# A change to a kernel

A Trainium2 kernel in raw Bass for eight cores. Each change is traced through the code before it is run; then its result is given, and at the end why.

## The inputs

From the reference program:

~~~python
kernel_name = 'mk_seq_postln_d1_jaxref_1024_d42590'
def setup_inputs(seed: int = 0):
    np.random.seed(seed)
    _w = jnp.asarray
    def _L0_attn_setup():
        import jax, jax.numpy as jnp
        import numpy as np
        NUM_HEADS = 16
        NEG = -1000000000.0
        def _split_heads(t, h):
            *lead, s, hd = t.shape
            return jnp.swapaxes(t.reshape(*lead, s, h, hd // h), -3, -2)
        key = jax.random.key(seed)
        ks = jax.random.split(key, 5)
        B, S, D = (4, 2048, 1024)
        scale = 1.0 / np.sqrt(D)
        return {'x': jax.random.normal(ks[0], (B, S, D), dtype=jnp.float32), 'WQ': jax.random.normal(ks[1], (D, D), dtype=jnp.float32) * scale, 'WK': jax.random.normal(ks[2], (D, D), dtype=jnp.float32) * scale, 'WV': jax.random.normal(ks[3], (D, D), dtype=jnp.float32) * scale, 'WO': jax.random.normal(ks[4], (D, D), dtype=jnp.float32) * scale}
    _L0_attn_in = _L0_attn_setup()
    def _L0_ffn_setup():
        import jax, jax.numpy as jnp
        import numpy as np
        EPS_RMS = 1e-06
        EPS_ACT = 1e-05
        def simple_rms_norm(x):
            ms = jnp.mean(jnp.square(x), axis=-1, keepdims=True)
            return x * jax.lax.rsqrt(ms + EPS_RMS)
        def activation_quant(x):
            absmax = jnp.max(jnp.abs(jax.lax.stop_gradient(x)), axis=-1, keepdims=True)
            scale = 127.0 / jnp.clip(absmax, EPS_ACT, None)
            q = jnp.clip(jnp.round(x * scale), -128.0, 127.0) / scale
            return x + jax.lax.stop_gradient(q - x)
        key = jax.random.key(seed)
        k1, k2, k3 = jax.random.split(key, 3)
        B, S, D_IN, D_OUT = (8, 8192, 1024, 1024)
        x = jax.random.normal(k1, (B, S, D_IN), dtype=jnp.float32)
        w_int8 = jax.random.randint(k2, (D_OUT, D_IN), -128, 128, dtype=jnp.int32)
        weight_scale = jnp.float32(127.0 / 0.06)
        bias = jax.random.normal(k3, (D_OUT,), dtype=jnp.float32) * 0.01
        return {'x': x, 'w_int8': w_int8, 'weight_scale': weight_scale, 'bias': bias}
    _L0_ffn_in = _L0_ffn_setup()
    _d = {
        "L0_attn_x": _L0_attn_in["x"],
        "L0_attn_WQ": _L0_attn_in["WQ"],
        "L0_attn_WK": _L0_attn_in["WK"],
        "L0_attn_WV": _L0_attn_in["WV"],
        "L0_attn_WO": _L0_attn_in["WO"],
        "L0_ffn_w_int8": _L0_ffn_in["w_int8"],
        "L0_ffn_weight_scale": _L0_ffn_in["weight_scale"],
        "L0_ffn_bias": _L0_ffn_in["bias"],
    }
    _x0 = _d["L0_attn_x"]
    _d["L0_attn_x"] = jax.random.normal(jax.random.fold_in(jax.random.key(seed), 1), (16, 2048, 1024), dtype=_x0.dtype)
    del _x0
    return _d
~~~

## The kernel

This version passes the check below.

~~~python
import numpy as np
from contextlib import ExitStack
import concourse.bass as bass
import concourse.mybir as mybir
from concourse.bass_utils import run_bass_kernel_spmd
F32 = mybir.dt.float32
F16 = mybir.dt.float16
BF16 = mybir.dt.bfloat16
I32 = mybir.dt.int32
AF = mybir.ActivationFunctionType
ALU = mybir.AluOpType
AX = mybir.AxisListType
NCORE = 8
BPC = 2
S = 2048
D = 1024
EXP_SHIFT = -15.0
RNE = 1536.0
NCH = 8
NZ = 4
VS = 66
BASE = 16512
SIZES = (("wq", 16384), ("wk", 16384), ("wv", 16384), ("wo", 16384),
         ("w8", 16384), ("kt", 32768), ("vx", 33792), ("xt", 8192),
         ("qo", 16384), ("pt", 8192), ("os", 2048), ("z", 4096 * NZ),
         ("q16", 2048), ("qt8", 4096), ("bias", 4096), ("mask", 256),
         ("iot", 512), ("sm", 1024))
OFF = {}
_o = BASE
for _n, _s in SIZES:
    OFF[_n] = _o
    _o += _s
assert _o <= 229344, _o
class Filler:
    def __init__(self, name, ns, ready, pieces, done):
        self.name = name
        self.ns = ns
        self.ready = ready
        self.pieces = pieces
        self.done = done
def build_nc():
    nc = bass.Bass("TRN2", target_bir_lowering=False)
    x_h = nc.dram_tensor("x", [BPC, S, D], F32, kind="ExternalInput")
    xt_h = nc.dram_tensor("xt", [BPC, D, S], F32, kind="ExternalInput")
    wq_h = nc.dram_tensor("wqt", [D, D], F32, kind="ExternalInput")
    wk_h = nc.dram_tensor("wkt", [D, D], F32, kind="ExternalInput")
    wv_h = nc.dram_tensor("wvt", [D, D], F32, kind="ExternalInput")
    wo_h = nc.dram_tensor("wot", [D, D], F32, kind="ExternalInput")
    w8_h = nc.dram_tensor("w8t", [D, D], I32, kind="ExternalInput")
    ws_h = nc.dram_tensor("wsc", [1, 1], F32, kind="ExternalInput")
    bias_h = nc.dram_tensor("bias", [1, D], F32, kind="ExternalInput")
    y_h = nc.dram_tensor("y", [BPC, S, D], F32, kind="ExternalOutput")
    with ExitStack() as ctx:
        e = ctx.enter_context
        def at(name, shape, dtype, key, skip=0):
            return nc.alloc_sbuf_tensor_at(name, shape, dtype,
                                           offset=OFF[key] + skip)
        WQ = at("WQ", [128, 8192], BF16, "wq")
        WK = at("WK", [128, 8192], BF16, "wk")
        WV = at("WV", [128, 8192], BF16, "wv")
        WO = at("WO", [128, 8192], BF16, "wo")
        W8 = at("W8", [128, 8192], BF16, "w8")
        KT = at("KT", [128, 16384], BF16, "kt")
        VX = at("VX", [128, 16 * 16 * VS], BF16, "vx")
        XT0 = at("XT0", [128, 4096], BF16, "vx", 12 * 16 * VS * 2)
        XT1 = at("XT1", [128, 4096], BF16, "xt")
        QO = at("QO", [128, 8192], BF16, "qo")
        PT = at("PT", [128, 4096], BF16, "pt")
        OS = at("OS", [128, 1024], BF16, "os")
        Z = at("Z", [128, NZ * 1024], F32, "z")
        Q16 = at("Q16", [128, 1024], F16, "q16")
        QB = at("QB", [128, 1024], BF16, "q16")
        O6 = at("O6", [128, 1024], BF16, "q16")
        QT8 = at("QT8", [128, 2048], BF16, "qt8")
        BIAS = at("BIAS", [128, 1024], F32, "bias")
        MASK = at("MASK", [128, 128], BF16, "mask")
        IOT = at("IOT", [128, 128], I32, "iot")
        SM = at("SM", [128, 256], F32, "sm")
        EB = SM[:, 160:161]
        WS127 = SM[:, 161:162]
        WSB = SM[:, 162:163]
        NHALF = SM[:, 164:166]
        RINV = SM[:, 168:184]
        ps = e(nc.psum_tensor("ps", [128, 4096], F32))
        sem = {k: e(nc.semaphore("sem_" + k)) for k in
               ("t", "v", "s", "m", "x0a", "x0b", "xt", "xv", "wo", "w8", "cb", "bi")}
        for j in range(4):
            sem["wk%d" % j] = e(nc.semaphore("sem_wk%d" % j))
            sem["wq%d" % j] = e(nc.semaphore("sem_wq%d" % j))
        for j in range(2):
            sem["wv%d" % j] = e(nc.semaphore("sem_wv%d" % j))
        for j in range(8):
            sem["ot%d" % j] = e(nc.semaphore("sem_ot%d" % j))
        sem["tr"] = e(nc.semaphore("sem_tr"))
        for j in range(NZ):
            sem["xl%d" % j] = e(nc.semaphore("sem_xl%d" % j))
            sem["ys%d" % j] = e(nc.semaphore("sem_ys%d" % j))
        block = e(nc.Block())
        ops = {k: [] for k in ("t", "v", "s", "g", "y")}
        count = {k: 0 for k in sem}
        known = {k: {} for k in ops}
        def emit(engine, fn):
            ops[engine].append(fn)
        def bump(key, n=1):
            count[key] += n
            return (key, count[key])
        def wait(engine, *toks):
            for key, val in toks:
                if known[engine].get(key, 0) >= val:
                    continue
                known[engine][key] = val
                emit(engine, lambda eng, s=sem[key], val=val:
                     eng.wait_ge(s, val))
        def ap(t, off, *dims):
            return bass.AP(t, off, [list(d) for d in dims])
        def wslice(w_h, W, c0, c1, key):
            def f(eng):
                src = ap(w_h, c0, (D, 128), (128 * D, 8), (1, c1 - c0))
                dst = ap(W, c0, (8192, 128), (1024, 8), (1, c1 - c0))
                eng.dma_start(dst, src).then_inc(sem[key], 16)
            emit("g", f)
            return bump(key, 16)
        def xt_load(dst_t, g, k0, k1, key):
            b, qc = g // 4, g % 4
            def f(eng):
                src = ap(xt_h, b * D * S + k0 * 128 * S + qc * 512,
                         (S, 128), (128 * S, k1 - k0), (1, 512))
                dst = ap(dst_t, k0 * 512, (4096, 128), (512, k1 - k0),
                         (1, 512))
                eng.dma_start(dst, src).then_inc(sem[key], 16)
            emit("g", f)
            return bump(key, 16)
        tok_xt = {}
        tok_w = {}
        x0a = xt_load(XT0, 0, 0, 4, "x0a")
        tok_w["k", 0] = wslice(wk_h, WK, 0, 256, "wk0")
        x0b = xt_load(XT0, 0, 4, 8, "x0b")
        tok_w["q", 0] = wslice(wq_h, WQ, 0, 256, "wq0")
        tok_xt[0] = (x0a, x0b)
        for j in range(1, 4):
            tok_w["k", j] = wslice(wk_h, WK, 256 * j, 256 * j + 256,
                                   "wk%d" % j)
            tok_w["q", j] = wslice(wq_h, WQ, 256 * j, 256 * j + 256,
                                   "wq%d" % j)
        for j in range(2):
            tok_w["v", j] = wslice(wv_h, WV, 512 * j, 512 * j + 512,
                                   "wv%d" % j)
        tok_xt[1] = (xt_load(XT1, 1, 0, 8, "xt"),)
        tok_w["o"] = wslice(wo_h, WO, 0, 1024, "wo")
        tok_w["8"] = wslice(w8_h, W8, 0, 1024, "w8")
        def f(eng):
            eng.iota(IOT[:, :], [[1, 128]],
                     channel_multiplier=-1).then_inc(sem["m"], 1)
        emit("g", f)
        tok_iota = bump("m")
        def f(eng):
            eng.dma_start(WSB, ap(ws_h, 0, (0, 128), (1, 1))
                          ).then_inc(sem["cb"], 16)
        emit("y", f)
        tok_cb = bump("cb", 16)
        def f(eng):
            eng.memset(EB, EXP_SHIFT)
            eng.memset(NHALF, -0.5)
            eng.memset(ap(VX, 64, (256 * VS, 128), (VS, 12 * 16), (1, 1)),
                       1.0).then_inc(sem["v"], 1)
        emit("v", f)
        tok_const = bump("v")
        wait("v", tok_cb, tok_iota)
        def f(eng):
            eng.tensor_single_scalar(MASK[:, :], IOT[:, :], 0.0, ALU.is_ge)
            eng.tensor_scalar(WS127, WSB, 1.0 / 127.0, None,
                              ALU.mult).then_inc(sem["v"], 1)
        consts_fn = f
        ops["v"], vhead = [], ops["v"]
        st = {"now": 0.0, "debt": 0.0, "evac": 0, "open": None, "dve": 0.0,
              "hold": 0.0}
        timed = []
        bg = []
        def later(ns, fn):
            timed.append((st["now"] + ns, len(timed), fn))
        def spend(ns):
            st["now"] += ns
            while True:
                due = [x for x in timed if x[0] <= st["now"]]
                if not due:
                    break
                x = min(due)
                timed.remove(x)
                x[2]()
            while (bg and st["now"] >= st["hold"]
                   and (st["dve"] <= st["now"] or len(bg) > 12)):
                cost, fn = bg.pop(0)
                dve_load(cost)
                fn()
        def dve_load(ns):
            st["dve"] = max(st["dve"], st["now"] - 800.0) + ns
        bank_free = {0: (), 1: ()}
        bank_time = {0: -1.0, 1: -1.0}
        main = []
        def bank_of(n):
            return ps[:, 3072 + n * 512:3072 + n * 512 + 512]
        def take(lst):
            for k, fl in enumerate(lst):
                if fl.ready():
                    return lst.pop(k)
            return None
        def open_bank(fl):
            held = st["open"][1] if st["open"] is not None else None
            n = min((k for k in (0, 1) if k != held),
                    key=lambda k: bank_time[k])
            wait("t", *bank_free[n])
            return [fl, n, list(fl.pieces(n))]
        def issue(cur):
            fl, n, pieces = cur
            ns, fn = pieces.pop(0)
            fn()
            st["now"] += ns
            if not pieces:
                bank_free[n] = (fl.done(n),)
                bank_time[n] = st["now"]
                if cur is st["open"]:
                    st["open"] = None
            spend(0.0)
            return ns
        def step():
            if st["open"] is None:
                fl = take(main)
                if fl is None:
                    return 0.0
                st["open"] = open_bank(fl)
            return issue(st["open"])
        def fill(budget):
            st["debt"] += budget
            while st["debt"] > 200.0:
                ns = step()
                if ns == 0.0:
                    st["debt"] = 0.0
                    break
                st["debt"] -= ns
        def left():
            n = sum(fl.ns for fl in main)
            if st["open"] is not None:
                n += sum(p[0] for p in st["open"][2])
            return n
        def force(name):
            if st["open"] is not None and st["open"][0].name == name:
                while st["open"] is not None:
                    step()
            for fl in main:
                if fl.name == name:
                    main.remove(fl)
                    cur = open_bank(fl)
                    while cur[2]:
                        issue(cur)
                    return
        def eight(n, lhs, rhs, toks):
            out = bank_of(n)
            def piece(p):
                def go():
                    if p == 0:
                        wait("t", *toks())
                    def f(eng):
                        for kk in (2 * p, 2 * p + 1):
                            mm = eng.matmul(out, lhs(kk), rhs(kk),
                                            start=(kk == 0), stop=(kk == 7),
                                            skip_group_check=True)
                        if p == 3:
                            mm.then_inc(sem["t"], 1)
                    emit("t", f)
                    if p == 3:
                        bump("t")
                return go
            return [(432.0, piece(p)) for p in range(4)]
        def t_tok():
            return ("t", count["t"])
        def evac_engine(g):
            qc = g % 4
            st["evac"] += 1
            i = st["evac"]
            if g < 0:
                return "s" if i % 2 else "v"
            if qc == 0:
                return "s"
            if qc == 1:
                return "s" if i % 2 else "v"
            return "v"
        def copy_out(engine, dst, src, key):
            if engine == "s":
                emit("s", lambda eng: eng.copy(dst, src).then_inc(
                    sem["s"], 1))
            else:
                dve_load(750.0)
                emit("v", lambda eng: eng.tensor_copy(dst, src).then_inc(
                    sem["v"], 1))
            return bump(engine)
        tok_q, tok_k, tok_v = {}, {}, {}
        state = {"g": -1}
        in_v = (0, 2, 5)
        def xt_of(g):
            return XT0 if g in in_v else XT1
        def proj_filler(which, g, i):
            W = WQ if which == "q" else WK
            X = xt_of(g)
            def pieces(n):
                return eight(
                    n,
                    lambda kk: W[:, kk * 1024 + i * 128:
                                 kk * 1024 + i * 128 + 128],
                    lambda kk: X[:, kk * 512:kk * 512 + 512],
                    lambda: (tok_w[which, i // 2],) + tok_xt[g])
            def done(n):
                en = evac_engine(state["g"])
                if which == "q":
                    sl = (g * 8 + i) % 16
                    dst = QO[:, sl * 512:sl * 512 + 512]
                else:
                    c0 = i * 2048 + (g % 4) * 512
                    dst = KT[:, c0:c0 + 512]
                wait(en, t_tok())
                tok = copy_out(en, dst, bank_of(n), en)
                (tok_q if which == "q" else tok_k)[g, i] = tok
                proj_left[g] -= 1
                if proj_left[g] == 0:
                    later(2500.0, lambda: next_xt(g, t))
                t = t_tok()
                return tok
            def ready():
                if g not in xt_there:
                    return False
                if which == "q" and g >= 2:
                    return wo_left.get(g - 2, 8) == 0
                if which == "k" and g == 4:
                    return state["s_done"].get(3, -1) >= i
                return True
            return Filler((which, g, i), 1728.0, ready, pieces, done)
        def v_filler(g, r, dc):
            X = xt_of(g)
            def pieces(n):
                return eight(
                    n,
                    lambda kk: X[:, kk * 512 + r * 128:
                                 kk * 512 + r * 128 + 128],
                    lambda kk: WV[:, kk * 1024 + dc * 512:
                                  kk * 1024 + dc * 512 + 512],
                    lambda: (tok_w["v", dc],) + tok_xt[g])
            def done(n):
                en = evac_engine(state["g"])
                row = (g % 4) * 4 + r
                dst = ap(VX, row * 16 * VS + dc * 8 * VS, (256 * VS, 128),
                         (VS, 8), (1, 64))
                src = ap(ps, 3072 + n * 512, (4096, 128), (64, 8),
                         (1, 64))
                wait(en, t_tok())
                tok = copy_out(en, dst, src, en)
                tok_v[g, r, dc] = tok
                proj_left[g] -= 1
                t = t_tok()
                if proj_left[g] == 0:
                    later(2500.0, lambda: next_xt(g, t))
                return tok
            def ready():
                if g not in xt_there:
                    return False
                if g == 4:
                    return state["o_done"].get(3, -1) >= dc * 4 + 3
                return True
            return Filler(("v", g, r, dc), 1728.0, ready, pieces, done)
        proj_left = {g: 24 for g in range(NCH)}
        xt_there = {0, 1}
        def next_xt(g, t):
            if g in (2, 5):
                wait("v", t)
                emit("v", lambda eng: eng.memset(
                    ap(VX, 12 * 16 * VS + 64, (256 * VS, 128),
                       (VS, 4 * 16), (1, 1)), 1.0).then_inc(sem["v"], 1))
                tok_ones[g // 4] = bump("v")
            nxt = {0: 2, 1: 3, 3: 4, 4: 6, 6: 7}.get(g)
            if nxt is not None:
                wait("g", t)
                tok_xt[nxt] = (xt_load(xt_of(nxt), nxt, 0, 8,
                                       "xv" if nxt in in_v else "xt"),)
                later(12000.0, lambda: xt_there.add(nxt))
        tok_ones = {}
        def xt5_load(t):
            wait("g", t)
            tok_xt[5] = (xt_load(XT0, 5, 0, 8, "xv"),)
            later(12000.0, lambda: xt_there.add(5))
        subs = [(g, 0, 4) for g in range(NCH - 1)]
        subs += [(NCH - 1, 0, 2), (NCH - 1, 2, 1), (NCH - 1, 3, 1)]
        units = []
        for su, (g, q0, nq) in enumerate(subs):
            first_k = 4 * (g % 4) + q0
            for hp in range(8):
                if nq == 4:
                    kinds = ["d0", "d1", "d2"] + list(range(first_k))
                elif nq == 2:
                    kinds = ["e"] + list(range(0, first_k, 2))
                else:
                    kinds = ["f"] + list(range(first_k % 4, first_k, 4))
                for kd in kinds:
                    units.append((su, hp, kd))
        tok_exp, tok_pv, tok_mask = {}, {}, {}
        tok_oe, tok_ot = {}, {}
        def s_matmuls(u):
            su, hp, kd = units[u]
            g, q0, nq = subs[su]
            k0 = 4 * (g % 4) + q0
            if nq == 1:
                keys = ([k0] + list(range(k0 % 4)) if kd == "f"
                        else list(range(kd, kd + 4)))
                return [(k, j * 128, q0 * 128, 128)
                        for j, k in enumerate(keys)]
            if nq == 2:
                if kd == "e":
                    return [(k0, 0, q0 * 128, 256),
                            (k0 + 1, 256, q0 * 128 + 128, 128)]
                return [(kd, 0, q0 * 128, 256), (kd + 1, 256, q0 * 128, 256)]
            if kd == "d0":
                return [(k0, 0, 0, 512)]
            if kd == "d1":
                return [(k0 + 1, 128, 128, 384), (k0 + 3, 0, 384, 128)]
            if kd == "d2":
                return [(k0 + 2, 256, 256, 256)]
            return [(kd, 0, 0, 512)]
        def emit_s(u):
            su, hp, kd = units[u]
            g = subs[su][0]
            b = g // 4
            if u >= 2:
                st["now"] = max(st["now"], exp_end[u - 2] + 100.0)
            force(("q", g, hp))
            force(("k", g, hp))
            mm = s_matmuls(u)
            wait("t", tok_q[g, hp],
                 *[tok_k[b * 4 + k // 4, hp] for k, _, _, _ in mm])
            if u >= 2:
                wait("t", tok_exp[u - 2])
            else:
                wait("t", tok_const)
            sl = (g * 8 + hp) % 16
            def f(eng):
                for k, c0, q0, n in mm:
                    for s_ in range(2):
                        p0 = 64 * s_
                        last = eng.matmul(
                            ps[:, (u % 2) * 1024 + s_ * 512 + c0:
                               (u % 2) * 1024 + s_ * 512 + c0 + n],
                            KT[p0:p0 + 64, hp * 2048 + k * 128:
                               hp * 2048 + k * 128 + 128],
                            QO[p0:p0 + 64, sl * 512 + q0:
                               sl * 512 + q0 + n],
                            start=True, stop=True, skip_group_check=True)
                last.then_inc(sem["t"], 1)
            emit("t", f)
            tok = bump("t")
            if u + 1 == len(units) or units[u + 1][1] != hp:
                state["s_done"][su] = hp
            wait("s", tok)
            if u >= 4:
                wait("s", tok_pv[u - 4])
            elif u == 0:
                wait("s", tok_const)
            pt0 = (u % 4) * 1024
            s0 = (u % 2) * 1024
            if kd in ("d2", "e", "f"):
                c0, nc_ = {"d2": (256, 256), "e": (0, 384),
                           "f": (0, 128 * len(mm))}[kd]
                dst = ap(PT, pt0 + c0, (4096, 128), (512, 2), (1, nc_))
                src = ap(ps, s0 + c0, (4096, 128), (512, 2), (1, nc_))
            else:
                dst = PT[:, pt0:pt0 + 1024]
                src = ps[:, s0:s0 + 1024]
            emit("s", lambda eng: eng.activation(
                dst, src, AF.Exp, bias=EB, scale=0.125
            ).then_inc(sem["s"], 1))
            tok_exp[u] = bump("s")
            cols = sum(n for _, _, _, n in mm)
            exp_end[u] = (max(exp_end.get(u - 1, 0.0), st["now"] + 600.0)
                          + 60.0 + 1.97 * cols)
            if kd in ("d0", "d1", "d2", "e", "f"):
                wait("g", tok_exp[u], tok_consts2[0])
                m0, step_, nb = {"d0": (0, 128, 1), "d1": (0, 128, 2),
                                 "d2": (256, 128, 1), "e": (0, 256, 2),
                                 "f": (0, 128, 1)}[kd]
                blk = ap(PT, pt0 + m0, (4096, 128), (512, 2), (step_, nb),
                         (1, 128))
                msk = ap(MASK, 0, (128, 128), (0, 2), (0, nb), (1, 128))
                emit("g", lambda eng: eng.tensor_tensor(
                    blk, blk, msk, ALU.mult).then_inc(sem["m"], 1))
                tok_mask[u] = bump("m")
            spend(100.0 + 216.0)
        def pv_lists(u):
            su, hp, kd = units[u]
            g, q0, nq = subs[su]
            k0 = 4 * (g % 4) + q0
            if kd == "e":
                return [(k0, 1, 128)], [(k0, 0, 0), (k0 + 1, 1, 256)]
            if nq == 1:
                if kd == "f":
                    return ([(k, 0, 128 + k * 128) for k in range(k0 % 4)],
                            [(k0, 0, 0)])
                return [(kd + j, 0, j * 128) for j in range(4)], []
            if nq == 2:
                return [(kd + j, q, j * 256 + q * 128)
                        for j in range(2) for q in range(2)], []
            if kd == "d0":
                return [(k0, q, q * 128) for q in (1, 2, 3)], [(k0, 0, 0)]
            if kd == "d1":
                return ([(k0 + 1, 2, 256), (k0 + 1, 3, 384)],
                        [(k0 + 1, 1, 128), (k0 + 3, 3, 0)])
            if kd == "d2":
                return [(k0 + 2, 3, 384)], [(k0 + 2, 2, 256)]
            return [(kd, q, q * 128) for q in range(4)], []
        pv_count = {}
        exp_end = {}
        def o_place(su, hp):
            nq = subs[su][2]
            if nq == 4:
                return 2048, 512, False
            return 2048 + ((su * 8 + hp) % 2) * 512, nq * 65, True
        def emit_pv(u, items, last_of_unit):
            su, hp, kd = units[u]
            g, q0, nq = subs[su]
            b = g // 4
            if not items:
                return
            n0 = pv_count.get((su, hp), 0)
            pv_count[su, hp] = n0 + len(items)
            first_k = 4 * (g % 4) + q0
            total = first_k * nq + nq * (nq + 1) // 2
            i = su * 8 + hp
            if n0 == 0 and i:
                back = 2 if nq < 4 and subs[(i - 2) // 8][2] < 4 else 1
                wait("t", tok_oe[(i - back) // 8, (i - back) % 8])
            o_at, o_head, one = o_place(su, hp)
            wait("t", tok_exp[u])
            for k, _, _ in items:
                key = (b * 4 + k // 4, k % 4, hp // 4)
                force(("v",) + key)
                wait("t", tok_v[key])
                if k >= 12:
                    wait("t", tok_ones[b])
            pt0 = (u % 4) * 1024
            items = list(items)
            def f(eng):
                for j, (k, q, c0) in enumerate(items):
                    for s_ in range(2):
                        h = hp * 2 + s_
                        last = eng.matmul(
                            ps[:, o_at + s_ * o_head + q * 65:
                               o_at + s_ * o_head + q * 65 + 65],
                            PT[:, pt0 + s_ * 512 + c0:
                               pt0 + s_ * 512 + c0 + 128],
                            VX[:, (k * 16 + h) * VS:(k * 16 + h) * VS + 65],
                            start=(n0 + j == 0 and not (one and s_)),
                            stop=(n0 + j == total - 1
                                  and not (one and not s_)),
                            skip_group_check=True)
                last.then_inc(sem["t"], 1)
            emit("t", f)
            tok = bump("t")
            if last_of_unit:
                tok_pv[u] = tok
            if pv_count[su, hp] == total:
                st["hold"] = 0.0
                o_out(su, hp)
            elif total - pv_count[su, hp] <= 4:
                st["hold"] = st["now"] + 2000.0
            spend(60.0 * len(items))
        def o_out(su, hp):
            g, q0, nq = subs[su]
            i = su * 8 + hp
            state["o_done"][su] = hp
            if (g, hp) == (3, 7):
                pv_end = t_tok()
                later(2000.0, lambda: xt5_load(pv_end))
            wait("v", t_tok())
            if su:
                wait("v", tok_ot[(i - 2) // 8, (i - 2) % 8])
            out, o_row, o0 = OS, 1024, (i % 2) * 512
            if su == 0 and i >= 2:
                out, o_row, o0 = ((O6, 1024, (i - 2) * 512) if i < 4 else
                                  (QT8, 2048, (i - 4) * 512))
            r0 = 168 + (i % 2) * 8
            o_at, o_head, _ = o_place(su, hp)
            def f(eng):
                eng.reciprocal(ap(SM, r0, (256, 128), (4, 2), (1, nq)),
                               ap(ps, o_at + 64, (4096, 128), (o_head, 2),
                                  (65, nq)))
                eng.drain()
                eng.tensor_tensor(
                    ap(out, o0, (o_row, 128), (64, 2), (128, nq), (1, 64)),
                    ap(ps, o_at, (4096, 128), (o_head, 2), (65, nq), (1, 64)),
                    ap(SM, r0, (256, 128), (4, 2), (1, nq), (0, 64)),
                    ALU.mult).then_inc(sem["v"], 1)
            emit("v", f)
            dve_load(350.0 + 160.0 * nq)
            tok_oe[su, hp] = bump("v")
            wait("y", tok_oe[su, hp])
            c0 = ((g * 8 + hp) % 16) * 512 + q0 * 128
            key = "ot%d" % (i % 2 if i >= 8 else i)
            emit("y", lambda eng: eng.dma_start_transpose(
                ap(QO, c0, (8192, 128), (128, nq), (1, 128)),
                out[:, o0:o0 + nq * 128]).then_inc(sem[key], 16))
            tok_ot[su, hp] = bump(key, 16)
            if hp == 7:
                later(5500.0 if su < len(subs) - 1 else 3800.0, lambda: state["ot_all"].add(su))
        tok_x, tok_store, tok_sm, tok_q16, tok_qt8 = {}, {}, {}, {}, {}
        tok_sm2, tok_out = {}, {}
        tflag = {"qt8": set(), "resid": set()}
        wo_left = {}
        def zt(n, c0=0, c1=1024):
            z0 = (n % NZ) * 1024
            return Z[:, z0 + c0:z0 + c1]
        def sm(n, c0, c1):
            s0 = (n % 4) * 40
            return SM[:, s0 + c0:s0 + c1]
        def rows(t_h, n, c0=0, c1=D):
            g, r = n // 4, n % 4
            return ap(t_h, (g // 4) * S * D + ((g % 4) * 512 + r * 128) * D
                      + c0, (D, 128), (1, c1 - c0))
        def x_load(n):
            if n >= 4 * NCH:
                return
            if n >= NZ:
                wait("y", tok_store[n - NZ])
            key = "xl%d" % (n % NZ)
            emit("y", lambda eng: eng.dma_start(
                zt(n), rows(x_h, n)).then_inc(sem[key], 16))
            tok_x[n] = bump(key, 16)
        def wo_filler(n, dc):
            g, r = n // 4, n % 4
            su = g if g < NCH - 1 else g + max(0, r - 1)
            def pieces(m):
                return eight(
                    m,
                    lambda kk: QO[:, ((g * 8 + kk) % 16) * 512 + r * 128:
                                  ((g * 8 + kk) % 16) * 512 + r * 128 + 128],
                    lambda kk: WO[:, kk * 1024 + dc * 512:
                                  kk * 1024 + dc * 512 + 512],
                    lambda: (tok_w["o"],) + tuple(tok_ot[su, h]
                                                  for h in range(8)))
            def done(m):
                wo_left[g] = wo_left.get(g, 8) - 1
                wait("v", t_tok(), tok_x[n])
                dve_load(750.0)
                z = zt(n, dc * 512, dc * 512 + 512)
                emit("v", lambda eng: eng.scalar_tensor_tensor(
                    z, bank_of(m), 1.0, z, ALU.mult, ALU.add
                ).then_inc(sem["v"], 1))
                tok = bump("v")
                z_half(n, dc)
                if dc == 1:
                    z_stats(n)
                return tok
            return Filler(("wo", n, dc), 1728.0,
                          lambda: su in state["ot_all"] and n in tok_x,
                          pieces, done)
        def z_half(n, j):
            z = zt(n, j * 512, j * 512 + 512)
            def stats(eng):
                eng.drain()
                eng.bn_stats(sm(n, 16 + 6 * j, 22 + 6 * j), z)
            def high(eng):
                eng.tensor_reduce(sm(n, 2 + j, 3 + j), z, AX.X, ALU.max)
            def low(eng):
                eng.tensor_reduce(sm(n, 4 + j, 5 + j), z, AX.X, ALU.min)
            for f in (stats, high, low):
                bg.append((690.0, lambda f=f: emit("v", f)))
        def z_stats(n):
            def col(j):
                return sm(n, j, j + 1)
            def f(eng):
                eng.drain()
                eng.bn_aggr(sm(n, 0, 2), sm(n, 16, 28))
                eng.tensor_tensor(col(2), col(2), col(3), ALU.max)
                eng.tensor_tensor(col(4), col(4), col(5), ALU.min)
                eng.drain()
                eng.tensor_scalar(col(30), col(1), 1e-5, None, ALU.add)
                eng.tensor_scalar(col(31), col(1), 1.0 + 1e-6, 1e-11,
                                  ALU.mult, ALU.add)
                eng.tensor_scalar(col(12), col(0), -1.0, None, ALU.mult)
                eng.tensor_scalar(col(8), col(2), col(0), None,
                                  ALU.subtract)
                eng.tensor_scalar(col(4), col(4), col(0), -1.0,
                                  ALU.subtract, ALU.mult)
                eng.drain()
                eng.tensor_tensor(col(9), col(8), col(4),
                                  ALU.max).then_inc(sem["v"], 1)
            def go():
                emit("v", f)
                wait("g", bump("v"))
                emit("g", lambda eng: eng.tensor_tensor(
                    sm(n, 6, 8), sm(n, 30, 32), NHALF, ALU.pow).then_inc(
                        sem["m"], 1))
                tok = bump("m")
                later(1500.0, lambda: bg.insert(0, (1200.0,
                                                    lambda: scales(n, tok))))
            bg.append((1200.0, go))
        def scales(n, tok):
            def col(j):
                return sm(n, j, j + 1)
            wait("v", tok)
            def f(eng):
                eng.tensor_scalar(col(10), col(9), col(7), 1e-5,
                                  ALU.mult, ALU.max)
                eng.drain()
                eng.reciprocal(col(11), col(10))
                eng.tensor_scalar(col(15), col(10), WS127, None, ALU.mult)
                eng.drain()
                eng.tensor_scalar(col(13), col(11), col(7), 127.0,
                                  ALU.mult, ALU.mult)
                eng.drain()
                eng.tensor_scalar(col(14), col(13), col(12), RNE,
                                  ALU.mult, ALU.add).then_inc(sem["v"], 1)
            emit("v", f)
            tok_sm[n] = bump("v")
            later(1500.0, lambda: quant(n))
        def quant(n):
            if n and n - 1 not in tok_qt8:
                later(300.0, lambda: quant(n))
                return
            if state["g"] % 4 == 3:
                bg.insert(0, (1000.0, lambda: quant_v(n)))
                return
            wait("s", tok_sm[n])
            if n:
                wait("s", tok_qt8[n - 1])
            emit("s", lambda eng: eng.activation(
                Q16[:, :], zt(n), AF.Identity, bias=sm(n, 14, 15),
                scale=sm(n, 13, 14)).then_inc(sem["s"], 1))
            tok_q16[n] = bump("s")
            quantized(n, 2200.0)
        def quant_v(n):
            if n:
                wait("v", tok_qt8[n - 1])
            def f(eng):
                eng.drain()
                eng.tensor_scalar(
                    Q16[:, :], zt(n), sm(n, 13, 14), sm(n, 14, 15), ALU.mult,
                    ALU.add).then_inc(sem["v"], 1)
            emit("v", f)
            tok_q16[n] = bump("v")
            quantized(n, 0.0)
        def quantized(n, ns):
            def integers():
                wait("v", tok_q16[n])
                emit("v", lambda eng: eng.tensor_scalar(
                    QB[:, :], Q16[:, :], -RNE, None, ALU.add).then_inc(
                        sem["v"], 1))
                turn(n, bump("v"))
            later(ns, lambda: bg.insert(0, (400.0, integers)))
            def resid(j):
                wait("v", tok_q16[n], tok_bias)
                z = zt(n, j * 512, j * 512 + 512)
                emit("v", lambda eng: eng.scalar_tensor_tensor(
                    z, z, sm(n, 6, 7), BIAS[:, j * 512:j * 512 + 512],
                    ALU.mult, ALU.add))
                if j == 1:
                    tflag["resid"].add(n)
            def queue_resid():
                bg.append((750.0, lambda: resid(0)))
                bg.append((750.0, lambda: resid(1)))
            later(ns + 300.0, queue_resid)
        def turn(n, tok):
            if n >= 2 and n - 2 not in tok_ffn:
                later(300.0, lambda: turn(n, tok))
                return
            wait("y", tok)
            if n >= 2:
                wait("y", tok_ffn[n - 2])
            t0 = (n % 2) * 1024
            emit("y", lambda eng: eng.dma_start_transpose(
                ap(QT8, t0, (2048, 128), (128, 8), (1, 128)),
                QB[:, :]).then_inc(sem["tr"], 16))
            tok_qt8[n] = bump("tr", 16)
            later(4000.0, lambda: tflag["qt8"].add(n))
        tok_ffn = {}
        def ffn_filler(n, dc):
            def pieces(m):
                return eight(
                    m,
                    lambda kk: QT8[:, (n % 2) * 1024 + kk * 128:
                                   (n % 2) * 1024 + kk * 128 + 128],
                    lambda kk: W8[:, kk * 1024 + dc * 512:
                                  kk * 1024 + dc * 512 + 512],
                    lambda: (tok_w["8"], tok_qt8[n]))
            def done(m):
                if dc == 1:
                    tok_ffn[n] = t_tok()
                wait("v", t_tok(), tok_sm[n])
                dve_load(800.0)
                z = zt(n, dc * 512, dc * 512 + 512)
                def f(eng):
                    if dc == 0:
                        eng.drain()
                    eng.scalar_tensor_tensor(
                        z, bank_of(m), sm(n, 15, 16), z, ALU.mult, ALU.add
                    ).then_inc(sem["v"], 1)
                emit("v", f)
                tok = bump("v")
                y_half(n, dc)
                if dc == 1:
                    y_stats(n)
                return tok
            return Filler(("ffn", n, dc), 1728.0,
                          lambda: n in tflag["qt8"] and n in tflag["resid"],
                          pieces, done)
        def y_half(n, j):
            def f(eng):
                eng.drain()
                eng.bn_stats(sm(n, 16 + 6 * j, 22 + 6 * j),
                             zt(n, j * 512, j * 512 + 512))
            bg.append((690.0, lambda: emit("v", f)))
        def y_stats(n):
            def f(eng):
                eng.drain()
                eng.bn_aggr(sm(n, 28, 30), sm(n, 16, 28))
                eng.drain()
                eng.tensor_scalar(sm(n, 30, 31), sm(n, 29, 30), 1e-5, None,
                                  ALU.add).then_inc(sem["v"], 1)
            def go():
                emit("v", f)
                on_act = state["g"] % 4 <= 1
                wait("g", bump("v"))
                def power(eng):
                    i = eng.tensor_tensor(sm(n, 31, 32), sm(n, 30, 31),
                                          SM[:, 164:165], ALU.pow)
                    if on_act:
                        eng.drain()
                        i = eng.tensor_scalar(
                            sm(n, 32, 33), sm(n, 28, 29), sm(n, 31, 32),
                            -1.0, ALU.mult, ALU.mult)
                    i.then_inc(sem["m"], 1)
                emit("g", power)
                tok_sm2[n] = bump("m")
                later(1800.0, lambda: out(n, on_act))
            bg.append((700.0, go))
        def out(n, on_act):
            if n == 4 * NCH - 1:
                wait("s", tok_sm2[n])
                emit("s", lambda eng: eng.activation(
                    zt(n, 0, 512), zt(n, 0, 512), AF.Identity,
                    bias=sm(n, 32, 33), scale=sm(n, 31, 32)).then_inc(
                        sem["s"], 1))
                t0 = bump("s")
                wait("v", tok_sm2[n])
                emit("v", lambda eng: eng.tensor_scalar(
                    zt(n, 512, 1024), zt(n, 512, 1024), sm(n, 28, 29),
                    sm(n, 31, 32), ALU.subtract, ALU.mult).then_inc(
                        sem["v"], 1))
                store(n, bump("v"), 512, 1024)
                store(n, t0, 0, 512)
            elif on_act:
                wait("s", tok_sm2[n])
                emit("s", lambda eng: eng.activation(
                    zt(n), zt(n), AF.Identity, bias=sm(n, 32, 33),
                    scale=sm(n, 31, 32)).then_inc(sem["s"], 1))
                store(n, bump("s"))
            else:
                def go():
                    wait("v", tok_sm2[n])
                    emit("v", lambda eng: eng.tensor_scalar(
                        zt(n), zt(n), sm(n, 28, 29), sm(n, 31, 32),
                        ALU.subtract, ALU.mult).then_inc(sem["v"], 1))
                    store(n, bump("v"))
                bg.append((900.0, go))
        def store(n, tok, c0=0, c1=1024):
            wait("y", tok)
            key = "ys%d" % (n % NZ)
            emit("y", lambda eng: eng.dma_start(
                rows(y_h, n, c0, c1), zt(n, c0, c1)).then_inc(sem[key], 16))
            tok_store[n] = bump(key, 16)
            later(4000.0, lambda: x_load(n + NZ))
        state["s_done"], state["o_done"] = {}, {}
        state["ot_all"] = set()
        tok_consts2 = [None]
        ops["v"] = vhead
        emit("v", consts_fn)
        tok_consts2[0] = bump("v")
        for i in range(8):
            main.append(proj_filler("k", 0, i))
            main.append(proj_filler("q", 0, i))
        for dc in range(2):
            for r in range(4):
                main.append(v_filler(0, r, dc))
        while main or st["open"]:
            step()
        wait("y", t_tok())
        for n in range(NZ):
            x_load(n)
        emit("y", lambda eng: eng.dma_start(
            BIAS[:, :], ap(bias_h, 0, (0, 128), (1, 1024))
        ).then_inc(sem["bi"], 16))
        tok_bias = bump("bi", 16)
        def chunk_list(g):
            P = [4 * (g - 1) + r for r in range(4)]
            wo = [[wo_filler(n, dc) for dc in range(2)] for n in P] \
                if g else [[]] * 4
            ff = [[ffn_filler(n, dc) for dc in range(2)] for n in P] \
                if g else [[]] * 4
            if g + 1 < NCH:
                k = [[proj_filler("k", g + 1, i)] for i in range(8)]
                q = [[proj_filler("q", g + 1, i)] for i in range(8)]
                v = [[v_filler(g + 1, r, dc)] for dc in range(2)
                     for r in range(4)]
            else:
                k = q = v = [[]] * 8
            late = []
            if g == 3:
                order = [wo[0], wo[1], k[0], ff[0], wo[2], k[1],
                         ff[1], wo[3], k[2], q[0], ff[2],
                         q[1], k[3], q[2], ff[3], v[0], v[1], q[3],
                         v[2], v[3]]
                late = [v[4], v[5], v[6], v[7], k[4], q[4], k[5], q[5],
                        k[6], q[6], k[7], q[7]]
            else:
                order = [wo[0], wo[1], k[0], k[1], k[2], k[3], ff[0],
                         wo[2], k[4], k[5], ff[1], k[6], wo[3], k[7],
                         v[0], ff[2], v[1], v[2], v[3], ff[3],
                         v[4], v[5], v[6], v[7], q[0], q[1], q[2], q[3]]
                late = [q[4], q[5], q[6], q[7]]
                if g == NCH - 1:
                    order = [wo[0], wo[1], ff[0], wo[2], ff[1], wo[3],
                             ff[2], ff[3]]
                if g == NCH - 2:
                    order = [wo[0], wo[1], wo[2]] + order[2:7] + order[8:]
                if g == 2:
                    order, late = order + late, []
            return sum(order, []), sum(late, [])
        def behind(tiles):
            fl = [wo_filler(n, dc) for n in tiles for dc in range(2)]
            fl += [ffn_filler(n, dc) for n in tiles for dc in range(2)]
            return fl
        carry = []
        pairs = {}
        for p in range(len(units) // 2):
            pairs.setdefault(subs[units[2 * p][0]][0], []).append(p)
        npair = len(units) // 2
        def pv_pair(p, gap, between=None):
            if p < 0:
                gap()
                if between is not None:
                    between()
                gap()
                return
            c, d = 2 * p, 2 * p + 1
            cu, cm = pv_lists(c)
            du, dm = pv_lists(d)
            emit_pv(c, cu, not cm)
            if units[c][:2] != units[d][:2]:
                if cm:
                    wait("t", tok_mask[c])
                    emit_pv(c, cm, True)
                gap()
                if between is not None:
                    between()
                emit_pv(d, du, not dm)
            else:
                gap()
                if between is not None:
                    between()
                emit_pv(d, du, not dm)
                if cm:
                    wait("t", tok_mask[c])
                    emit_pv(c, cm, True)
            if dm:
                wait("t", tok_mask[d])
                emit_pv(d, dm, True)
            gap()
        for g in range(NCH):
            state["g"] = g
            mine, late = chunk_list(g)
            if g == NCH - 1:
                mine += carry
                carry = []
                tiles = [4 * g, 4 * g + 1, 4 * g + 2]
                mine += behind(tiles)
            main.extend(carry)
            main.extend(mine)
            carry = late
            gaps = [2 * len(pairs[g])]
            def gap():
                ns = left() / max(1, gaps[0])
                if g == NCH - 1:
                    ns = min(ns, 600.0)
                fill(ns)
                gaps[0] -= 1
            for p in pairs[g]:
                emit_s(2 * p)
                if g % 4 == 3:
                    pv_pair(p - 1, gap, lambda p=p: emit_s(2 * p + 1))
                else:
                    emit_s(2 * p + 1)
                    pv_pair(p - 1, gap)
        state["g"] = NCH
        def gap():
            fill(1728.0)
        pv_pair(npair - 1, gap)
        main.extend(behind([4 * NCH - 1]))
        idle = [0]
        def warm():
            if idle[0] == 0:
                wait("t", tok_exp[len(units) - 1], tok_exp[len(units) - 2])
            idle[0] += 1
            emit("t", lambda eng: eng.matmul(
                ps[:, 0:512], WO[:, 0:128], WO[:, 0:512], start=True,
                stop=True, skip_group_check=True))
        while main or st["open"] or timed or bg:
            if step() == 0.0:
                if main and idle[0] < (12 if len(main) > 2 else 57):
                    warm()
                    spend(216.0)
                else:
                    spend(100.0)
        for n in range(4 * NCH - NZ, 4 * NCH):
            wait("y", tok_store[n])
        @block.tensor
        def _(eng):
            for fn in ops["t"]:
                fn(eng)
        @block.vector
        def _(eng):
            for fn in ops["v"]:
                fn(eng)
        @block.scalar
        def _(eng):
            for fn in ops["s"]:
                fn(eng)
        @block.gpsimd
        def _(eng):
            for fn in ops["g"]:
                fn(eng)
        @block.sync
        def _(eng):
            for fn in ops["y"]:
                fn(eng)
    return nc
_NC_CACHE = None
def kernel(L0_attn_x, L0_attn_WQ, L0_attn_WK, L0_attn_WV, L0_attn_WO,
           L0_ffn_w_int8, L0_ffn_weight_scale, L0_ffn_bias):
    global _NC_CACHE
    x = np.ascontiguousarray(np.asarray(L0_attn_x, dtype=np.float32))
    xt = np.ascontiguousarray(np.swapaxes(x, 1, 2))
    wqt = np.ascontiguousarray(np.asarray(L0_attn_WQ, np.float32).T)
    wkt = np.ascontiguousarray(np.asarray(L0_attn_WK, np.float32).T)
    wvt = np.ascontiguousarray(np.asarray(L0_attn_WV, np.float32).T)
    wot = np.ascontiguousarray(np.asarray(L0_attn_WO, np.float32).T)
    w8t = np.ascontiguousarray(np.asarray(L0_ffn_w_int8, np.int32).T)
    wsc = np.asarray(L0_ffn_weight_scale, np.float32).reshape(1, 1)
    bias = np.asarray(L0_ffn_bias, np.float32).reshape(1, D)
    if _NC_CACHE is None:
        _NC_CACHE = build_nc()
    nc = _NC_CACHE
    in_maps = []
    for c in range(NCORE):
        in_maps.append({
            "x": np.ascontiguousarray(x[c * BPC:(c + 1) * BPC]),
            "xt": np.ascontiguousarray(xt[c * BPC:(c + 1) * BPC]),
            "wqt": wqt, "wkt": wkt, "wvt": wvt, "wot": wot,
            "w8t": w8t, "wsc": wsc, "bias": bias,
        })
    res = run_bass_kernel_spmd(nc, in_maps, core_ids=list(range(NCORE)))
    out = np.concatenate([np.asarray(r["y"]) for r in res.results], axis=0)
    return np.ascontiguousarray(out.astype(np.float32))
~~~

## The check

Each version is built for the chip and then run in the instruction-level simulator with its race detector on. The run must end, and the outputs must be finite and agree with the reference within bounds. A version can fail by a data race, a semaphore race, a deadlock, NaN or inf, wrong values, a read of memory that it has not written, or a refusal by the build. The simulator fills memory that was never written with NaN and refuses most reads of bytes that still belong to an earlier tile.

## Change 1, to the kernel above

~~~diff
--- before.py
+++ after.py
@@ -400,7 +400,7 @@
                 for kd in kinds:
                     units.append((su, hp, kd))
         tok_exp, tok_pv, tok_mask = {}, {}, {}
-        tok_oe, tok_ot = {}, {}
+        tok_oa, tok_oe, tok_ot = {}, {}, {}
         def s_matmuls(u):
             su, hp, kd = units[u]
             g, q0, nq = subs[su]
@@ -529,9 +529,11 @@
             first_k = 4 * (g % 4) + q0
             total = first_k * nq + nq * (nq + 1) // 2
             i = su * 8 + hp
+            before = None
             if n0 == 0 and i:
                 back = 2 if nq < 4 and subs[(i - 2) // 8][2] < 4 else 1
-                wait("t", tok_oe[(i - back) // 8, (i - back) % 8])
+                before = ((i - back) // 8, (i - back) % 8)
+                wait("t", (tok_oe if nq < 4 else tok_oa)[before])
             o_at, o_head, one = o_place(su, hp)
             wait("t", tok_exp[u])
             for k, _, _ in items:
@@ -542,9 +544,9 @@
                     wait("t", tok_ones[b])
             pt0 = (u % 4) * 1024
             items = list(items)
-            def f(eng):
-                for j, (k, q, c0) in enumerate(items):
-                    for s_ in range(2):
+            def head(s_):
+                def f(eng):
+                    for j, (k, q, c0) in enumerate(items):
                         h = hp * 2 + s_
                         last = eng.matmul(
                             ps[:, o_at + s_ * o_head + q * 65:
@@ -556,8 +558,13 @@
                             stop=(n0 + j == total - 1
                                   and not (one and not s_)),
                             skip_group_check=True)
-                last.then_inc(sem["t"], 1)
-            emit("t", f)
+                    if s_ == 1:
+                        last.then_inc(sem["t"], 1)
+                return f
+            emit("t", head(0))
+            if before is not None:
+                wait("t", tok_oe[before])
+            emit("t", head(1))
             tok = bump("t")
             if last_of_unit:
                 tok_pv[u] = tok
@@ -588,13 +595,17 @@
                                ap(ps, o_at + 64, (4096, 128), (o_head, 2),
                                   (65, nq)))
                 eng.drain()
-                eng.tensor_tensor(
-                    ap(out, o0, (o_row, 128), (64, 2), (128, nq), (1, 64)),
-                    ap(ps, o_at, (4096, 128), (o_head, 2), (65, nq), (1, 64)),
-                    ap(SM, r0, (256, 128), (4, 2), (1, nq), (0, 64)),
-                    ALU.mult).then_inc(sem["v"], 1)
+                for s_ in range(2):
+                    eng.tensor_tensor(
+                        ap(out, o0 + s_ * 64, (o_row, 128), (128, nq),
+                           (1, 64)),
+                        ap(ps, o_at + s_ * o_head, (4096, 128), (65, nq),
+                           (1, 64)),
+                        ap(SM, r0 + s_ * 4, (256, 128), (1, nq), (0, 64)),
+                        ALU.mult).then_inc(sem["v"], 1)
             emit("v", f)
             dve_load(350.0 + 160.0 * nq)
+            tok_oa[su, hp] = bump("v")
             tok_oe[su, hp] = bump("v")
             wait("y", tok_oe[su, hp])
             c0 = ((g * 8 + hp) % 16) * 512 + q0 * 128
~~~

### Trace

1. The hunks, in order.
- Hunk 1 adds the dict `tok_oa`.
- Hunk 2, in `emit_pv`: `before` names the earlier (su, hp). The first TensorE wait becomes `tok_oa[before]` when nq is 4 and stays `tok_oe[before]` when nq < 4. Semaphore `v`.
- Hunks 3 and 4: the PV matmuls go from item-major to head-major. All of head 0 is issued, then `wait("t", tok_oe[before])`, then all of head 1, which carries the `t` increment. PSUM columns 2048 to 3071, banks 4 and 5.
- Hunk 5, in `o_out`: one `tensor_tensor` becomes two, one per head, each incrementing `v`. Two bumps give `tok_oa` and `tok_oe`. Buffers: OS, O6, QT8, SM (r0 = 168 or 176), ps.

2. Semaphore counts. In `o_out`, `f` now has two `then_inc(sem["v"], 1)` and the code has two `bump("v")`. With the count at c beforehand, `tok_oa` = c+1 (head 0) and `tok_oe` = c+2 (head 1). `wait("y", tok_oe[su, hp])` covers both halves before the transpose. On `t`, `last.then_inc` fires only for `s_ == 1`, followed by one `bump("t")`. The Trainium skill, "TensorE: Matmul & The Clock Gate", states that matmuls start and end in program order, so that increment also covers head 0. `emit_pv` returns early on empty `items`, so `last` is always bound. The counts agree.

3. Is `tok_oa[before]` defined when it is read? With nq = 4, back = 1. For i = 1, `before` = (0,0); for i = 8, (0,7); for i = 55, (6,6). It is set in the same `o_out` call as `tok_oe[before]`, so it exists whenever the key that the old line read exists. For i = 0, `before` is None and neither wait is emitted.

4. Banks for nq = 4. `o_place` returns `2048, 512, False`. Head 0 writes columns 2048 + q·65 up to 2307, and 2048/512 = bank 4. Head 1 writes 2560 to 2819, bank 5.
VectorE for group i−1 runs in this order: `reciprocal` reads columns 2048+64+65q and 2560+64+65q (both banks), then `eng.drain()`, then multiply 0 reads bank 4 only, then multiply 1 reads bank 5 only.
Can head 0 of group i overwrite bytes still being read? It waits for `tok_oa`, attached to multiply 0. The reciprocal ended at the drain before multiply 0, so both readers of bank 4 are complete.
Can it collide with multiply 1, which may still be running? The Trainium skill, "PSUM — Partial Sum Buffer", makes a collision a matter of the same bank and quadrant, and says a `first_mm` clears bits only in the bank holding the output. Multiply 1 is in bank 5 and head 0 in bank 4, so neither the access nor the clear reaches it.
Head 1's first matmul follows `wait("t", tok_oe[before])`, which closes bank 5.

5. Does anything slip between the two heads? `force(("v",) + key)` and the waits on `tok_exp`, `tok_v` and `tok_ones` are all emitted before `head(0)`. Only the `tok_oe` wait lies between the heads. Forced fillers write `bank_of(n)`, columns 3072 upward, banks 6 and 7. Can the new wait close a cycle? Multiply 1 sits in the same emitted `f` as multiply 0 with no wait between them, so once `tok_oa` is met nothing holds back `tok_oe`. Later calls for the same group have n0 > 0 and follow in TensorE order.

6. Written-bits for nq = 4, su = 0, total = 10. `one` is False, so start is `n0 + j == 0` for each head. The first call is d0's unmasked list, q = 1, 2, 3. Head 0: j = 0 starts and clears bank 4, and q = 2 and 3 find clear bits and overwrite. Head 1 does the same in bank 5. The masked item q = 0 later overwrites on clear bits. Each bank receives its matmuls in the same sequence as under item-major order. `stop` falls on n0 + j = 9 for both heads.

7. Written-bits for nq = 2, su = 7. `one` is True and `o_head` = 130, so both heads share a bank, 4 for even i and 5 for odd i. total = 12·2 + 3 = 27. The first call is `[(k0, 1, 128)]`, one item: head 0 starts and clears the bank, and head 1 has no start and overwrites columns 195 to 259. Later calls have no start. Each (head, q) column range is overwritten on first touch and accumulated after, in unchanged key order. The last item: head 0 gets no stop, and head 1's final matmul gets it.

8. nq = 1. For su = 8, k0 = 14 and the first call is items k = 0, 1 at q = 0; for su = 9, k0 = 15 and k = 0, 1, 2. `o_head` = 65. New order: head 0 j = 0 starts, j = 1 adds onto columns 0 to 64. Head 1 j = 0 has `start` False because of `not (one and s_)`. Its columns 65 to 129 were cleared by head 0's start and not written since, so it overwrites, and j = 1 adds. There is one start per bank per group and it is still the first matmul issued. total = 15 for su = 8: kind "f" gives 3 and kinds 2, 6, 10 give 12.

9. Waits for nq < 4. The first wait is `tok_oe[before]`, the full evacuation, and the second is dropped by `known`. At i = 56, `subs[6][2]` = 4, so back = 1 and `before` = (6,7), which used banks 4 and 5. At i = 57, (57−2)//8 = 6, back = 1. From i = 58 back = 2, the same parity and bank, through i = 79 with `before` = (9,5). No nq = 4 group follows an nq < 4 group, so `tok_oa` is never awaited for a shared bank.

10. The split access patterns. Output: the old dim `(64, 2)` becomes offset `o0 + s_ * 64`; head 0 writes columns q·128 + 0..63 and head 1 q·128 + 64..127. These are disjoint, so the neighbouring multiplies have no write overlap and neither reads the other's output. PSUM: `(o_head, 2)` becomes `o_at + s_ * o_head`. SM: `(4, 2)` becomes `r0 + s_ * 4`, matching the reciprocal's output, columns 168 to 175 or 176 to 183. Each operand is [128, nq, 64], with one PSUM input, one SBUF input and all starting at partition 0. A bf16 offset of 64 elements is 128 bytes, which is aligned. Both multiplies read SM after the drain. SM columns at r0 are rewritten two groups later, with the drain of group i+1 in between. `wait("v", tok_ot[...])` still precedes `f` and guards OS.

11. Weighing. The counts match, no cycle was found, accumulation per column is unchanged, and no space is added. The riskiest new access is head 0's start matmul into bank 4 while multiply 1 reads bank 5. It is closed by the bank split `2048, 512` with the wait on `tok_oa`, and bank 5 is closed by `wait("t", tok_oe[before])`. The remaining risk is the detector's treatment of two adjacent VectorE writes interleaved in one tile, whose bytes are disjoint. The forecast is a pass.

Verdict before the run: it passes the check (chance of passing: 88 in 100).

### Result

The version passed the check. It also gave the right result on a Trainium2 chip.

## Why change 1 passed

A near version failed with a data race:

~~~text
PsumBankConflict: PSUM bank conflict (core 0): PE WRITE(ps) and the earlier DVE READ(ps) both use PSUM bank 4, partitions 0-31, and nothing orders them: the earlier instruction is DVE instruction #1072 and engine PE is only synchronized with DVE instructions through #1071.
Prior Instruction I-11974 : DVE TensorTensor out=[dt.bfloat16@OS_54_set+64:[[1024, 128], [128, 2], [1, 64]]] in=[dt.float32@ps_set+2178:[[4096, 128], [65, 2], [1, 64]], dt.float32@SM_63_set+172:[[256, 128], [1, 2], [0, 64]]] op=AluOpType.mult  update:S[sem_v]++1
[cut]
~~~

From that version to this one:

~~~diff
--- before.py
+++ after.py
@@ -534,5 +534,5 @@
                 back = 2 if nq < 4 and subs[(i - 2) // 8][2] < 4 else 1
                 before = ((i - back) // 8, (i - back) % 8)
-                wait("t", tok_oa[before])
+                wait("t", (tok_oe if nq < 4 else tok_oa)[before])
             o_at, o_head, one = o_place(su, hp)
             wait("t", tok_exp[u])
~~~

The weak place is the first TensorE wait of a group, `wait("t", (tok_oe if nq < 4 else tok_oa)[before])`. The rule comes from the Trainium skill, "PSUM — Partial Sum Buffer": two engines must be kept apart by bank and quadrant, even on disjoint columns. The message applies the same rule.

For nq = 4, `o_place` returns `2048, 512, False`. Head 0 owns bank 4 and head 1 owns bank 5, so `tok_oa` frees bank 4, and `wait("t", tok_oe[before])` frees bank 5 before head 1 writes. For nq < 4 the head stride is `nq * 65`, both heads share a bank, and only `tok_oe` frees it.

The near version waited on `tok_oa[before]` in every case. I-11974 reads ps at 2178 = 2048 + 130 with count 2, and SM at 172 = 168 + 4. That is head 1's multiply of an even group of su = 7, in bank 4. TensorE was synchronized through #1071, likely head 0's multiply, and not #1072.

The writer is cut from the message; it is likely head 0 of the group two later. The reader is likely group 58, 60 or 62, since group 57 already waits on `tok_oe` of group 56.

The trace in hindsight. Step 9 decided it, with step 7: it saw that both heads share one bank for nq < 4 and that the first wait there is the full `tok_oe`, which is the line the near version lacked. Step 4 closed the nq = 4 case by the bank split. Step 11 ranked the nq = 4 overlap as riskiest and did not single out the `nq < 4` condition. Its open doubt, two adjacent VectorE writes to disjoint interleaved bytes of one tile, raised no race in the simulator, and the chip run gave the right result. No step rested on left-out lines.

To carry over. When a PSUM evacuation is split so that TensorE can restart on the first half's semaphore, work out the bank of each half for every layout that the placement function returns. Where both halves lie in one bank and quadrant, the first matmul must wait for the last read.
